# A change to a kernel

A Trainium2 kernel in raw Bass. Each change is traced through the code before it is run; then its result is given, and at the end why.

## The inputs

From the reference program:

~~~python
kernel_name = 'mk_gnn_preln_d4_gnn_r8_101bf7'
~~~

The reference program's inputs, by name, type and shape:

~~~text
x: float32 [12500, 16]
src: int32 [400000]
dst: int32 [400000]
edge_attr_16: float32 [400000, 16]
edge_attr_8: float32 [400000, 8]
edge_type_230: int32 [400000]
node_vec1: float32 [12500, 1]
L0_gnn_rel_weight: float32 [230, 16, 16]
L0_gnn_loop_weight: float32 [16, 16]
L0_gnn_rel_emb: float32 [230, 16]
L1_gnn_W_msg_tp: float32 [16, 8, 16]
L1_gnn_W_msg_lin: float32 [16, 16]
L1_gnn_W_upd_tp: float32 [16, 16, 16]
L1_gnn_W_upd_lin: float32 [16, 16]
L2_gnn_W_gcn: float32 [16, 48]
L2_gnn_W1: float32 [48, 32]
L2_gnn_b1: float32 [32]
L2_gnn_W2: float32 [32, 16]
L2_gnn_b2: float32 [16]
L3_gnn_W1: float32 [16, 256]
L3_gnn_b1: float32 [256]
L3_gnn_W2: float32 [256, 256]
L3_gnn_b2: float32 [256]
L3_gnn_root: float32 [16, 16]
L3_gnn_bias: float32 [16]
L3_gnn_gamma: float32 [16]
L3_gnn_beta: float32 [16]
~~~

## The kernel

This version passes the check below. Parts that the changes do not touch are left out, as marked.

~~~python
from contextlib import ExitStack
import concourse.bass as bass
from concourse import mybir
ALU = mybir.AluOpType
ACT = mybir.ActivationFunctionType
AX = mybir.AxisListType
F32 = mybir.dt.float32
I32 = mybir.dt.int32
BF16 = mybir.dt.bfloat16
MAX = bass.bass_isa.ReduceOp.max
ds = bass.ds
P = 128
N = 12500
E = 400000
D = 16
R = 230
DE = 8
NB = -(-N // P)
NP = NB * P
GB = 7
NG = NB // GB
G = 5
SUP = E // (P * G)
S = 5
TC = S * G
CH = SUP // S
PAIRS = CH // 2
WIN = 128
ACCN = NP + P
VW = 32
LEFT = "hmhmlh"
RIGHT = "hhmmhl"
K6 = 6 * D + 3
HROW = D + 3 * D // 2
TROW = R * D
PIECE = 2 * 368
NPIECE = TROW // PIECE
C = 0.01
SQC = 0.1
EPS = 1e-6
MIN_NORM = 1e-10
BALL_EPS = 1e-5
LN_EPS = 1e-5
NORM_MSG = 1.0 / float((D * DE) ** 0.5)
NORM_UPD = 1.0 / D
NORM_LIN = 0.25
FAST, GENERAL = "sorted", "general"
W_BANK = (2, 3, 5, 2, 3)
W_AGO = (2, 2, 5, 3, 3)
YW = D * DE
ATANH_TERMS = 10
WEIGHT_DMAS = 5 * GB + 2 * GB + 4 + 2 + 5 + 6 + 3 + 1
SEQS = [("loop", NG, GB * D, 2), ("table1", NG, GB * YW, 2), ("msg_lin", NG, GB * D, 2), ("update", NG, GB * 256, 1),
        ("upd_lin", NG, GB * D, 2), ("gcn1", NG, GB * 32, 2), ("gcn2", -(-NB // 4), 4 * D, 2),
        ("bias_w", NG, GB * D, 2), ("root", NG, GB * D, 2)]
SEQ_GROUPS = {n: g for n, g, _, _ in SEQS}
SEQ_COLS = {n: c for n, _, c, _ in SEQS}
SEQ_SLOTS = {n: s for n, _, _, s in SEQS}
SEQ = {n: sum(g for _, g, _, _ in SEQS[:i]) for i, (n, _, _, _) in enumerate(SEQS)}
def gnn_kernel(nc, t, out):
    ctx = ExitStack()
    with ctx:
        def sb(name, shape, dt=F32):
            return ctx.enter_context(nc.sbuf_tensor(name, shape, dt))
        def sem(name):
            return ctx.enter_context(nc.semaphore(name))
        def flat(a):
            return a.rearrange("p b w -> p (b w)")
        msg_tab = nc.dram_tensor("message_table", [NP * R, D], F32)
        y_tab = nc.dram_tensor("layer1_table", [NP + WIN, YW], F32)
        z_tab = nc.dram_tensor("layer2_table", [NP, D], F32)
        h_tab = nc.dram_tensor("layer3_table", [NP, HROW], F32)
        wc_dram = nc.dram_tensor("layer2_weight", [D, 32], F32)
        acc16 = [nc.dram_tensor(f"acc16_{g}", [ACCN, D], F32) for g in range(G)]
        acc32 = [nc.dram_tensor(f"acc32_{g}", [ACCN, VW], F32) for g in range(G)]
        x = sb("x", [P, NB, D])
        h = sb("h", [P, NB, D])
        src = sb("src", [P, SUP, G], I32)
        dst = sb("dst", [P, SUP, G], I32)
        tix = sb("tix", [P, SUP, G], I32)
        rel = sb("rel", [P, SUP, G])
        base_i = sb("base_i", [P, SUP + 3], I32)
        base_p = sb("base_p", [P, SUP])
# ... lines 84 to 91 left out
        part = sb("part", [P, 1])
# ... lines 93 to 96 left out
        fits = sb("fits", [P, 2])
        flag = sb("flag", [P, 1], I32)
# ... lines 99 to 108 left out
        cbd = sb("cbd", [P, GB * 32])
# ... lines 110 to 112 left out
        wc = sb("wc", [D, 32])
# ... lines 114 to 174 left out
        ps = ctx.enter_context(nc.psum_tensor("ps", [P, 8, 512], F32))
        psf = ps[:, :, :].rearrange("p b n -> p (b n)")
        cleared, consts, x_in, weights_in, idx_in, iota_done = (
            sem("cleared"), sem("consts"), sem("x_in"), sem("weights_in"), sem("idx_in"), sem("iota_done"))
        rel_in = sem("rel_in")
        base_asked, base_done = sem("base_asked"), sem("base_done")
        range_ready, range_reduced, flag_ready = sem("range_ready"), sem("range_reduced"), sem("flag_ready")
# ... lines 182 to 190 left out
        wc_done, wc_copied, wc_stored, cbd_in = sem("wc_done"), sem("wc_copied"), sem("wc_stored"), sem("cbd_in")
# ... lines 192 to 210 left out
                def s(name):
                    name = f"L{layer}_{name}"
                    if name not in loop_sems:
                        loop_sems[name] = sem(name)
                    return loop_sems[name]
# ... lines 216 to 246 left out
        def by_tile(a):
            return a.rearrange("(s p g) -> p s g", p=P, g=G)
        def by_tile_rows(a):
            return a.rearrange("(s p g) w -> p s (g w)", p=P, g=G)
        def node_rows(a):
            return a[0:NP, :].rearrange("(p b) w -> p (b w)", p=P)
        def run_chunks(eng, body, peel=False):
            if peel:
                body(0, 0, False)
                body(0, 1, False)
            with eng.Fori(int(peel), PAIRS) as k:
                body(k, 0, False)
                body(k, 1, False)
            body(PAIRS, 0, True)
        def either(eng, layer, fn):
            fit = eng.value_load(flag[0:1, 0:1], min_val=0, max_val=1)
            with eng.If(fit > 0):
                fn(loops[layer, FAST])
            with eng.Else():
                fn(loops[layer, GENERAL])
        def slot_of(par, j):
            return (S * par + j) % 2
        def slot_count(k, par, j):
            return S * k + (S * par + j) // 2 + 1
        def table_piece(par, i):
            q = 2 * ((NPIECE * par + i) % 2)
            return ps[:, q:q + 2, 0:PIECE // 2]
        def ea_blocks(par, first):
            return ea6[:, par, :, 0:4 * D].rearrange("p t (a w) -> p t a w", a=2)[:, :, :, first * D:first * D + D]
        def group_out(name, g):
            n, slots = SEQ_COLS[name], SEQ_SLOTS[name]
            first = 2 * (g % slots)
            banks = max(1, n // 448)
            if banks == 1:
                return ps[:, first, 0:n]
            return ps[:, first:first + banks, 0:448]
        def turn_out(g, cols):
            return ps[0:cols, 6 + g % 2, 0:P]
        block = ctx.enter_context(nc.Block())
        @block.sync
        def _(sp):
# ... lines 288 to 290 left out
            sp.wait_ge(cleared, 1)
            sp.dma_start(flat(x[0:last, :, :]), t["x"][0:full, :].rearrange("(p b) d -> p (b d)", b=NB)).then_inc(x_in, 16)
            sp.dma_start(flat(x[last:last + 1, 0:N - full, :]),
                         flat_x[full * D:N * D].rearrange("(a n) -> a n", a=1)).then_inc(x_in, 16)
            for tile, name in ((dst, "dst"), (src, "src"), (tix, "edge_type_230")):
                sp.dma_start(tile[:, :, :], by_tile(t[name])).then_inc(idx_in, 16)
            sp.dma_start(wt[0:D, :].rearrange("k (r o) -> k r o", o=D),
                         t["L0_gnn_rel_weight"].rearrange("r i o -> i r o")).then_inc(rel_in, 16)
            for q in range(3):
                sp.dma_start(wt[6 * D + q:6 * D + q + 1, :], t["L0_gnn_rel_emb"].rearrange("(a r) o -> a (r o)", a=1)).then_inc(rel_in, 16)
            sp.wait_ge(rel_in, 64)
            for q in range(1, 6):
                sp.dma_start(wt[D * q:D * q + D, :], wt[0:D, :]).then_inc(rel_in, 16)
            for s in t_stored:
                sp.sem_inc(s, 16)
            tdram = msg_tab[:, :].rearrange("(p b r) w -> p b (r w)", p=P, b=NB)
            with sp.Fori(0, NB // 2) as k:
                for par in range(2):
                    b = 2 * k + par
                    sp.wait_ge(t_evA, 3 * b + 4)
                    sp.wait_ge(t_evD, 2 * b + 3)
                    sp.dma_start(tdram[:, ds(b, 1), :], tbuf[:, par:par + 1, :]).then_inc(t_stored[par], 16)
            def edges(L):
                if L.dedupe:
                    sp.wait_ge(acc_cleared, L.layer + 1)
                    for g in range(G):
                        sp.dma_start(L.acc[g][:, :].rearrange("(p n) w -> p (n w)", p=P),
                                     accT[:, 0:ACCN // P * L.width]).then_inc(L.acc_zeroed, 16)
                def load_ea(k, par):
                    c = 2 * k + par
                    sp.wait_ge(L.ea_ready, c + 1)
                    sp.dma_start(ea[:, par, :, :].rearrange("p (s g) w -> p s (g w)", g=G),
                                 by_tile_rows(t["edge_attr_16"])[:, ds(S * c, S), :]).then_inc(L.ea_in[par], 16)
                def body(k, par, last):
                    c = 2 * k + par
                    if L.layer == 1:
                        sp.wait_ge(L.ea_free, c + 1)
                        sp.dma_start(ea8[:, par, :, :].rearrange("p (s g) w -> p s (g w)", g=G),
                                     by_tile_rows(t["edge_attr_8"])[:, ds(S * c, S), :]).then_inc(L.ea_in[par], 16)
                    if L.layer == 3 and not last:
                        load_ea(k + par, 1 - par)
# ... lines 332 to 336 left out
                    for j in range(S):
# ... lines 338 to 341 left out
                        if L.pick:
                            sp.dma_start(drow[:, slot, :], t["dst"][ds(s * P * G, P * G)].partition_broadcast(P))\
                              .then_inc(L.keys_in[slot], 16)
                            sp.wait_ge(L.picked, s + 1)
                            sp.dma_start(ywin[:, slot, :], y_tab[ds(bases[j + 1], WIN), :]).then_inc(L.ywin_in[slot], 16)
                if L.layer == 3:
                    load_ea(0, 0)
                if L.dedupe or L.layer == 3:
                    run_chunks(sp, body)
                if L.dedupe:
                    w = L.width * NB
                    sp.wait_ge(L.loop_done, 1)
                    for g in range(4):
                        sp.dma_start(accT[:, g * w:(g + 1) * w], node_rows(L.acc[g])).then_inc(L.acc_loaded, 16)
                    sp.wait_ge(L.agg_done, 1)
                    sp.dma_start(accT[:, 0:w], node_rows(L.acc[4])).then_inc(L.acc_loaded, 16)
            sp.wait_ge(flag_ready, 1)
            either(sp, 0, edges)
            for g in range(NG):
                sp.wait_ge(product_used, SEQ["table1"] + g + 1)
                sp.dma_start(node_rows(y_tab)[:, g * GB * YW:(g + 1) * GB * YW],
                             gout[:, (g % 2) * GB * YW:(g % 2 + 1) * GB * YW]).then_inc(y_stored[g % 2], 16)
            sp.dma_start(y_tab[NP:NP + WIN, :], ones[:, :]).then_inc(table_stored, 16)
            for s in y_stored:
                sp.wait_ge(s, 16 * (NG // 2))
# ... lines 367 to 380 left out
        def _(pool):
# ... lines 382 to 397 left out
            def before_dma():
                pool.sem_inc(pool_turn, 1)
            def edges(L):
                def gather(k, par):
                    c = 2 * k + par
                    pool.wait_ge(L.idx_staged, c + 1)
                    pool.wait_ge(L.rows_free, c + 1)
                    before_dma()
                    o = rows3 if L.layer == 3 else rows
                    for i in range(TC):
                        pool.indirect_dma_start(o[:, par, i, :], None, L.table[:, :],
                                                bass.IndirectOffsetOnAxis(ap=ibuf[:, par, i:i + 1], axis=0))\
                            .then_inc(L.gathered[par], 16)
                def gather_y(k, par, j):
                    s, slot = S * (2 * k + par) + j, slot_of(par, j)
                    pool.wait_ge(L.idx_staged, 2 * k + par + 1)
                    pool.wait_ge(L.rows_free, s + 1)
                    before_dma()
                    for g in range(G):
                        pool.indirect_dma_start(yrow[:, slot, g, :], None, L.table[:, :],
                                                bass.IndirectOffsetOnAxis(ap=ibuf[:, par, G * j + g:G * j + g + 1], axis=0))\
                            .then_inc(L.gathered[slot], 16)
# ... lines 420 to 435 left out
                def body(k, par, last):
                    if L.layer == 1:
                        for j in range(S):
# ... lines 439 to 441 left out
                            scatter(k, par, j)
                        return
                    if L.window:
                        gather(k, par)
                        return
                    if not last:
                        gather(k + par, 1 - par)
                    for j in range(S):
# ... lines 450 to 462 left out
                if L.dedupe:
                    for g in range(G):
                        pool.wait_ge(L.scattered[g], 16 * SUP)
                    pool.sem_inc(L.loop_done, 1)
            pool.wait_ge(flag_ready, 1)
# ... lines 468 to 470 left out
        def _(act):
            act.wait_ge(cleared, 1)
            small_in = lambda o, i: act.dma_start(o, i).then_inc(weights_in, 16)
            for q, name in enumerate(("L0_gnn_loop_weight", "L1_gnn_W_msg_lin", "L1_gnn_W_upd_lin", None, "L3_gnn_root")):
                w = t["L3_gnn_b2"].rearrange("(i o) -> i o", o=D) if name is None else t[name]
                for b in range(GB):
                    small_in(wbd[D * b:D * b + D, q, D * b:D * b + D], w)
            for b in range(GB):
                small_in(ybd[D * b:D * b + D, YW * b:YW * (b + 1)], t["L1_gnn_W_msg_tp"].rearrange("i j h -> i (j h)"))
                small_in(ubd[D * b:D * b + D, 256 * b:256 * (b + 1)], t["L1_gnn_W_upd_tp"].rearrange("i h k -> i (h k)"))
            for b in range(4):
                small_in(w2bd[32 * b:32 * b + 32, D * b:D * b + D], t["L2_gnn_W2"])
            with nc.allow_non_contiguous_dma(reason="768 numbers, once"):
                small_in(wgT[:, :], t["L2_gnn_W_gcn"].rearrange("i k -> k i"))
            small_in(w1g[:, :], t["L2_gnn_W1"])
            for tile, name in ((b1g, "L2_gnn_b1"), (b2g, "L2_gnn_b2"), (bias3, "L3_gnn_bias"),
                               (gamma3, "L3_gnn_gamma"), (beta3, "L3_gnn_beta")):
                small_in(tile[:, :], t[name].partition_broadcast(P))
            for q in range(6):
                small_in(w1raw[D * q:D * q + D, :], t["L3_gnn_W1"])
            for q in range(3):
                small_in(w1raw[6 * D + q:6 * D + q + 1, :], t["L3_gnn_b1"].rearrange("(a n) -> a n", a=1))
            small_in(w2x[:, :, :], t["L3_gnn_W2"].rearrange("(a k) n -> k a n", a=2))
            act.wait_ge(wc_copied, 1)
            act.dma_start(wc_dram[:, :], wc[:, :]).then_inc(wc_stored, 16)
            act.wait_ge(wc_stored, 16)
            for b in range(GB):
                act.dma_start(cbd[D * b:D * b + D, 32 * b:32 * b + 32], wc_dram[:, :]).then_inc(cbd_in, 16)
            asked = [0]
            def fn(func, o, i, scale=1.0):
                asked[0] += 1
                act.wait_ge(fn_asked, asked[0])
                act.activation(o, i, func, scale=scale).then_inc(fn_done, 1)
            fn(ACT.Sqrt, nv[1][:, :], nv[0][:, :])
            act.sem_inc(t_evA, 1)
            with act.Fori(0, NB // 2) as k:
                for par in range(2):
                    b = 2 * k + par
                    act.wait_ge(t_stored[par], 16 * k + 16)
                    for i in range(0, NPIECE, 2):
                        act.wait_ge(t_prod, NPIECE * b + i + 1)
                        act.activation(tbuf[:, par, i * PIECE:(i + 1) * PIECE].rearrange("p (a n) -> p a n", a=2),
                                       table_piece(par, i), ACT.Copy).then_inc(t_evA, 1)
            def ea_step_h(L, k, par):
                c = 2 * k + par
                act.wait_ge(L.ea_in[par], 16 * (k + 1))
                if not (isinstance(c, int) and c < 2):
                    act.wait_ge(L.ea_turned, S * (c - 1))
                x3 = ea[:, par, :, :]
                act.activation(ea_blocks(par, 0), x3.unsqueeze(2).to_broadcast([P, TC, 2, D]), ACT.Copy)
                act.activation(ea6[:, par, :, 5 * D:6 * D], x3, ACT.Copy)
                act.drain()
                act.sem_inc(L.ea_h, 1)
            def ea_step_m(L, k, par):
                act.wait_ge(L.ea_rest, 2 * (2 * k + par) + 1)
                act.activation(ea_blocks(par, 1), rest[:, :, :].unsqueeze(2).to_broadcast([P, TC, 2, D]), ACT.Copy)
                act.drain()
                act.sem_inc(L.ea_h, 1)
            def ea_step_l(L, k, par):
                act.wait_ge(L.ea_rest, 2 * (2 * k + par) + 2)
                act.activation(ea6[:, par, :, 4 * D:5 * D], rest[:, :, :], ACT.Copy).then_inc(L.ea_ready, 1)
            def edges(L):
# ... lines 533 to 538 left out
                def copy_turned(s, slot):
                    act.wait_ge(L.ea_turned, s + 1)
                    act.activation(eaT[:, slot, :], ps[0:K6, 4, 0:G * P // 2].bitcast(BF16), ACT.Copy)\
                       .then_inc(L.ea_copied, 1)
                if L.in_parts:
                    copy_turned(0, 0)
                def body(k, par, last):
# ... lines 546 to 599 left out
        def _(pe):
# ... lines 601 to 604 left out
            mm.then_inc(base_done, 1)
            pe.wait_ge(weights_in, 16 * WEIGHT_DMAS)
            pe.matmul(ps[0:D, 2, 0:32], wgT[:, :], w1g[:, :], start=True, stop=True).then_inc(wc_done, 1)
            def turn(par, n):
                pe.wait_ge(t_staged, n)
                pe.transpose(ps[0:K6, 6 + par, 0:P // 2].bitcast(BF16), stg[:, par, :], ident_b[:, :]).then_inc(t_turned, 1)
            def column(k, par, last):
                b = 2 * k + par
# ... lines 613 to 633 left out
                def turn(g):
                    a = lhs(g)
                    pe.transpose(turn_out(g, a.shape[1]), a, ident[:, :]).then_inc(turned, 1)
# ... lines 637 to 654 left out
            def group_of(a):
                return lambda g: flat(a[:, GB * g:GB * g + GB, :])
            def edges(L):
# ... lines 658 to 661 left out
                if L.pick:
                    pe.sem_inc(L.picked, 2)
                def window(k, par, j):
                    s, slot = S * (2 * k + par) + j, slot_of(par, j)
                    pe.wait_ge(L.matrix_ready, s + 1)
# ... lines 667 to 690 left out
                def pick(k, par, j):
                    s, slot = S * (2 * k + par) + j, slot_of(par, j)
                    pe.wait_ge(L.pick_ready, s + 1)
                    pe.wait_ge(L.ywin_in[slot], 16 * slot_count(k, par, j))
                    for g in range(G):
                        a = 1024 * slot + YW * g
                        mm = pe.matmul(psf[:, a:a + YW], picks[:, slot, g:G * P:G], ywin[:, slot, :], start=True, stop=True)
                    mm.then_inc(L.picked, 1)
                def turn_ea(k, par, j):
                    if j == 0:
                        pe.wait_ge(L.ea_ready, 2 * k + par + 3)
                    for q in range(G):
                        mm = pe.transpose(ps[0:K6, 4, q * P // 2:(q + 1) * P // 2].bitcast(BF16),
                                          ea6[:, par, G * j + q, :], ident_b[:, :])
                    mm.then_inc(L.ea_turned, 1)
                def hidden(k, par, i):
                    c, j, g = 2 * k + par, i // G, i % G
                    s, slot = S * c + j, slot_of(par, j)
                    if g == 0:
                        if not L.in_parts:
                            turn_ea(k, par, j)
                        pe.wait_ge(L.ea_copied, s + 1)
                    ts = (par + i) % 2
                    for a in range(2):
                        mm = pe.matmul(ps[:, ts, P * a:P * a + P], w1[:, P * a:P * a + P], eaT[:, slot, P * g:P * g + P],
                                       start=True, stop=True)
                    mm.then_inc(L.hid_done, 1)
                def edge_weights(k, par, i):
                    n = TC * (2 * k + par) + i
                    ts = (par + i) % 2
                    pe.wait_ge(L.relu_done, n + 1)
                    pe.wait_ge(L.w_used, n + 6 - W_AGO[i % G])
                    for a in range(2):
                        mm = pe.matmul(ps[:, W_BANK[i % G], 0:256], hid[:, ts, P * a:P * a + P], w2x[:, a, :],
                                       start=(a == 0), stop=(a == 1))
                    mm.then_inc(L.w_done, 1)
# ... lines 727 to 772 left out
                if L.window:
                    pe.wait_ge(L.sums_taken, SUP + 2)
                    for n in range(NB):
                        q, r = n // 14, n % 14
# ... lines 777 to 790 left out
            sequence("upd_lin", group_of(big), wbd[:, 2, :])
            pe.wait_ge(cbd_in, 16 * GB)
            either(pe, 2, edges)
            sequence("gcn1", group_of(big), cbd[:, :])
# ... lines 795 to 802 left out
        def _(dve):
            tt, ts_, stt = dve.tensor_tensor, dve.tensor_scalar, dve.scalar_tensor_tensor
            asked = [0]
            def ask(ins=None):
                dve.drain()
                dve.sem_inc(fn_asked, 1)
                asked[0] += 1
                dve.wait_ge(fn_done, asked[0])
            def total(o, i, op=ALU.add):
                dve.tensor_reduce(o, i, AX.X, op)
            def each(v, d=D):
                return v.unsqueeze(2).to_broadcast([P, v.shape[1], d])
            def squares(o, i):
                tt(agg[:, :, 0:D], i, i, ALU.mult)
                dve.drain()
                total(o, agg[:, :, 0:D])
                dve.drain()
            def layer_norm():
                total(nv[0][:, :], x[:, :, :])
                dve.drain()
                ts_(nv[0][:, :], nv[0][:, :], 1.0 / D, None, ALU.mult)
                dve.drain()
                tt(h[:, :, :], x[:, :, :], each(nv[0][:, :]), ALU.subtract)
                dve.drain()
                squares(nv[0][:, :], h[:, :, :])
                ts_(nv[0][:, :], nv[0][:, :], 1.0 / D, LN_EPS, ALU.mult, ALU.add)
                ask()
                dve.reciprocal(nv[2][:, :], nv[1][:, :])
                dve.drain()
                tt(h[:, :, :], h[:, :, :], each(nv[2][:, :]), ALU.mult)
                dve.drain()
                ts_(h[:, :, :], h[:, :, :], 0.0, None, ALU.max)
                dve.drain()
            def clipped(o, i):
                ts_(o, i, MIN_NORM, None, ALU.max)
            dve.memset(x[:, :, :], 0.0)
            dve.memset(wbd[:, :, :], 0.0)
            for tile in (ybd, ubd, cbd, w2bd):
                dve.memset(tile[:, :], 0.0)
            dve.memset(ea6[:, :, :, :], 1.0)
# ... lines 843 to 846 left out
            dve.tensor_copy(part[:, :], part_i[:, :])
            ts_(junk[:, :], part_i[:, :], float(NP), None, ALU.add)
            ts_(mask[:, :], mask_i[:, :], float(N), None, ALU.is_lt)
            dve.wait_ge(consts, 1)
# ... lines 851 to 854 left out
            for tile, letter, bias_row in ((in_h, "h", 0), (in_m, "m", 1), (in_l, "l", 2)):
# ... lines 856 to 863 left out
                dve.drain()
            def right_parts(o, w, a, b):
                dve.tensor_copy(a, w)
                dve.drain()
                tt(w, w, a, ALU.subtract)
                dve.drain()
                dve.tensor_copy(b, w)
                dve.drain()
                tt(w, w, b, ALU.subtract)
                ts_(o, a, in_h[0:K6, :], None, ALU.mult)
                dve.drain()
                stt(o, b, in_m[0:K6, :], o, ALU.mult, ALU.add)
                dve.drain()
                stt(o, w, in_l[0:K6, :], o, ALU.mult, ALU.add)
                dve.drain()
            def left_parts(x3, rest3, hm, mm_, l, h2):
                twice = [P, x3.shape[1], 2, D]
                dve.tensor_copy(hm, x3.unsqueeze(2).to_broadcast(twice))
                dve.tensor_copy(h2, x3)
                dve.drain()
                tt(rest3, x3, h2, ALU.subtract)
                dve.drain()
                dve.tensor_copy(mm_, rest3.unsqueeze(2).to_broadcast(twice))
                dve.drain()
                tt(rest3, rest3, mm_[:, :, 0, :], ALU.subtract)
                dve.drain()
                dve.tensor_copy(l, rest3)
            dve.wait_ge(idx_in, 48)
            stt(tix[:, :, :], src[:, :, :], float(R), tix[:, :, :], ALU.mult, ALU.add)
            dve.tensor_copy(rel[:, :, :], dst[:, :, :])
            dve.drain()
            dve.sem_inc(base_asked, 1)
            dve.wait_ge(base_done, 1)
            dve.memset(base_i[:, 0:1], 0)
            dve.tensor_copy(base_i[:, 1:SUP + 1], psf[:, 0:SUP])
            ts_(base_p[:, :], psf[:, 0:SUP], part[:, 0:1], None, ALU.add)
            tt(rel[:, :, :], rel[:, :, :], psf[:, 0:SUP].unsqueeze(2).to_broadcast([P, SUP, G]), ALU.subtract)
            dve.drain()
            relf = rel[:, :, :].rearrange("p s g -> p (s g)")
            dve.tensor_reduce(range_in[:, 0:1], relf, AX.X, ALU.min, negate=True)
            dve.tensor_reduce(range_in[:, 1:2], relf, AX.X, ALU.max)
            dve.drain()
            dve.sem_inc(range_ready, 1)
            dve.wait_ge(range_reduced, 1)
            ts_(fits[:, 0:1], range_all[:, 0:1], 0.5, None, ALU.is_lt)
            ts_(fits[:, 1:2], range_all[:, 1:2], WIN - 0.5, None, ALU.is_lt)
            dve.drain()
            tt(flag[:, :], fits[:, 0:1], fits[:, 1:2], ALU.mult)
            dve.drain()
            dve.sem_inc(flag_ready, 1)
            dve.wait_ge(wc_done, 1)
            dve.tensor_copy(wc[:, :], ps[0:D, 2, 0:32]).then_inc(wc_copied, 1)
            dve.wait_ge(x_in, 32)
            layer_norm()
            squares(nv[0][:, :], h[:, :, :])
            clipped(nv[0][:, :], nv[0][:, :])
            dve.drain()
            ts_(nv[0][:, :], nv[0][:, :], C, None, ALU.mult)
            dve.drain()
            ts_(nv[1][:, :], nv[0][:, :], 1.0 / (2 * ATANH_TERMS + 1), 1.0 / (2 * ATANH_TERMS - 1), ALU.mult, ALU.add)
            dve.drain()
            for n in range(ATANH_TERMS - 2, -1, -1):
                tt(nv[1][:, :], nv[1][:, :], nv[0][:, :], ALU.mult)
                dve.drain()
                ts_(nv[1][:, :], nv[1][:, :], 1.0 / (2 * n + 1), None, ALU.add)
                dve.drain()
            tt(htan[:, :, :], h[:, :, :], each(nv[1][:, :]), ALU.mult)
            dve.drain()
            blocks = htan6[:, :, 0:4 * D].rearrange("p b (a w) -> p b a w", a=2)
            dve.memset(htan6[:, :, 6 * D:K6], 1.0)
            left_parts(htan[:, :, :], big[:, :, :], blocks[:, :, :, 0:D], blocks[:, :, :, D:2 * D],
                       htan6[:, :, 4 * D:5 * D], htan6[:, :, 5 * D:6 * D])
            dve.wait_ge(rel_in, 16 * 9)
            right_parts(wt6, wt, accT[0:K6, 0:TROW // 2].bitcast(BF16), accT[0:K6, TROW // 2:TROW].bitcast(BF16))
            dve.wait_ge(weights_in, 16 * WEIGHT_DMAS)
            right_parts(w1[:, :], w1raw[:, :], accT[0:K6, 0:128].bitcast(BF16), accT[0:K6, 128:256].bitcast(BF16))
            def stage(par, b):
                dve.tensor_copy(stg[:, par, :].unsqueeze(1), htan6[:, ds(b, 1), :]).then_inc(t_staged, 1)
                dve.wait_ge(t_turned, b + 1)
                dve.tensor_copy(lt[:, par, :], ps[0:K6, 6 + par, 0:P // 2].bitcast(BF16)).then_inc(t_lhs, 1)
            def column(k, par, last):
                b = 2 * k + par
                if not last:
                    stage(1 - par, b + 1)
                dve.wait_ge(t_stored[par], 16 * k + 16)
                for i in range(1, NPIECE, 2):
                    dve.wait_ge(t_prod, NPIECE * b + i + 1)
                    dve.tensor_copy(tbuf[:, par, i * PIECE:(i + 1) * PIECE].rearrange("p (a n) -> p a n", a=2),
                                    table_piece(par, i)).then_inc(t_evD, 1)
# ... lines 953 to 961 left out
            def edges(L):
                if L.gathers:
                    dve.sem_inc(L.rows_free, 2)
                if L.layer == 1:
                    dve.sem_inc(L.ea_free, 2)
                if L.window:
                    dve.sem_inc(L.sums_taken, 2)
                else:
                    dve.sem_inc(L.keys_free, 2)
                if L.layer == 3:
                    dve.sem_inc(L.w_used, 5)
                def stage_idx(k, par):
                    c = 2 * k + par
                    dve.tensor_copy(ibuf[:, par, :].rearrange("p (s g) -> p s g", g=G),
                                    L.idx[:, ds(S * c, S), :]).then_inc(L.idx_staged, 1)
                def onehots(k, par, j):
                    s, slot = S * (2 * k + par) + j, slot_of(par, j)
                    dve.wait_ge(L.sums_done, s + 1)
                    tt((onehot_b if L.in_parts else onehot)[:, slot, :, :], iota[:, :].unsqueeze(1).to_broadcast([P, G, WIN]),
                       rel[:, ds(s, 1), :].rearrange("p a g -> p (a g)").unsqueeze(2).to_broadcast([P, G, WIN]),
                       ALU.is_equal).then_inc(L.matrix_ready, 1)
                def add_window(k, par, j, base):
                    s, slot = S * (2 * k + par) + j, slot_of(par, j)
                    dve.wait_ge(L.sums_done, s + 3)
                    kk = 3 * VW if L.in_parts else VW
                    o = accT[0:kk, ds(base, WIN)]
                    tt(o, o, ps[0:kk, 6 + slot, 0:WIN], ALU.add)
                    dve.drain()
                    dve.sem_inc(L.sums_taken, 1)
                def compare(k, par, j):
                    s, slot = S * (2 * k + par) + j, slot_of(par, j)
                    dve.wait_ge(L.keys_in[slot], 16 * (2 if L.pick else 1) * slot_count(k, par, j))
                    if L.pick:
                        dve.wait_ge(L.picked, s + 1)
                        ts_(picks[:, slot, :], drow[:, slot, :], base_p[:, ds(s, 1)], None, ALU.is_equal)\
                            .then_inc(L.pick_ready, 1)
                    dve.wait_ge(L.sums_done, s + 1)
# ... lines 999 to 1003 left out
                def key_of(s):
                    return L.key[:, ds(s, 1), :].rearrange("p a g -> p (a g)")
                def place(k, par, j):
                    s, slot = S * (2 * k + par) + j, slot_of(par, j)
                    dve.wait_ge(L.sums_taken, s + 3)
                    dve.wait_ge(L.slot_done, s + 1)
                    n = G * L.step
                    powers = summed[:, slot, D:n:D + 1] if L.layer == 1 else summed[:, slot, n:n + G]
                    ts_(cnt[:, :], powers, pow_i[:, 1:2].bitcast(F32), 2.5, ALU.mult, ALU.is_lt)
                    ts_(keyd[:, :], key_of(s), junk[:, 0:1], None, ALU.subtract)
                    dve.drain()
                    tt(keyd[:, :], cnt[:, :], keyd[:, :], ALU.mult)
                    dve.drain()
                    ts_(idx2[:, slot, :], keyd[:, :], junk[:, 0:1], None, ALU.add)
                    dve.drain()
                    dve.sem_inc(L.idx2_ready, 1)
                def values0(k, par):
# ... lines 1021 to 1027 left out
                    dve.drain()
                    clipped(sv[0][:, :], n2)
                    dve.drain()
                    dve.sem_inc(L.norm_asked, 1)
# ... lines 1032 to 1073 left out
                def values3(k, par, j, between=lambda g: None):
                    s, slot = S * (2 * k + par) + j, slot_of(par, j)
                    for g in range(G):
                        dve.wait_ge(L.w_done, G * s + g + 1)
                        tt(work[:, 256 * g:256 * g + 256].rearrange("p (i o) -> p i o", o=D),
                           ps[:, W_BANK[g], 0:256].rearrange("p (i o) -> p i o", o=D),
                           rows3[:, par, G * j + g, 0:D].unsqueeze(2).to_broadcast([P, D, D]), ALU.mult).then_inc(L.w_used, 1)
                        between(g)
                    dve.drain()
                    products = work[:, :].rearrange("p (g i o) -> p g o i", i=D, o=D)
                    if L.in_parts:
                        total(msg[:, :, :], products)
                        dve.drain()
                        dve.wait_ge(L.sums_done, s + 1)
                        v = [vparts[:, slot, :, q, 0:D] for q in range(3)]
                        dve.tensor_copy(v[0], msg[:, :, :])
                        dve.drain()
                        tt(msg[:, :, :], msg[:, :, :], v[0], ALU.subtract)
                        dve.drain()
                        dve.tensor_copy(v[1], msg[:, :, :])
                        dve.drain()
                        tt(v[2], msg[:, :, :], v[1], ALU.subtract).then_inc(L.vals_ready, 1)
                    else:
                        total(vals[:, par, G * j:G * j + G, 0:D], products)
                        dve.tensor_copy(vals[:, par, G * j:G * j + G, D:2 * D], rows3[:, par, G * j:G * j + G, 0:D])
                        dve.drain()
                        dve.sem_inc(L.vals_ready, 1)
                    if j == S - 1:
                        if L.in_parts:
                            dve.wait_ge(L.x_ready, S * (2 * k + par) + S)
                        dve.sem_inc(L.rows_free, 1)
                def ea_rest_h(k, par):
                    dve.wait_ge(L.ea_h, 2 * (2 * k + par) + 1)
                    tt(rest[:, :, :], ea[:, par, :, :], ea6[:, par, :, 0:D], ALU.subtract).then_inc(L.ea_rest, 1)
                def ea_rest_m(k, par):
                    dve.wait_ge(L.ea_h, 2 * (2 * k + par) + 2)
                    tt(rest[:, :, :], rest[:, :, :], ea6[:, par, :, D:2 * D], ALU.subtract).then_inc(L.ea_rest, 1)
                def body(k, par, last):
                    c = 2 * k + par
                    if L.gathers and not last:
                        stage_idx(k + par, 1 - par)
                    if L.window:
                        _, bases = nc.values_load_multi_w_load_instructions(
                            base_i[0:1, ds(S * c, S + 1)], engines=[dve.engine], min_val=0, max_val=NP)
                    if L.layer == 1:
                        dve.wait_ge(L.ea_in[par], 16 * (k + 1))
                    else:
                        dve.wait_ge(L.gathered[par], 16 * TC * (k + 1))
                    if L.layer == 0:
                        values0(k, par)
                    if L.layer == 2:
                        dve.tensor_copy(vals[:, par, :, 0:D], rows[:, par, :, :])
                        dve.drain()
                        dve.sem_inc(L.vals_ready, S)
                        dve.sem_inc(L.rows_free, 1)
                    for j in range(S if L.in_parts else 0):
                        def between(g):
                            if g == 0:
                                onehots(k, par, j)
                            if g == 3 and j:
                                add_window(k, par, j - 1, bases[j])
                            elif g == 3 and not (isinstance(k, int) and k + par == 0):
                                add_window(k - 1 + par, 1 - par, S - 1, bases[0])
                            if g == 2 and not last and j in (1, 2):
                                (ea_rest_h if j == 1 else ea_rest_m)(k + par, 1 - par)
                        values3(k, par, j, between)
                    if L.in_parts:
                        return
                    for j in range(S):
                        if L.window:
                            onehots(k, par, j)
                        elif L.layer != 1:
                            compare(k, par, j)
                        elif j < S - 1:
                            compare(k, par, j + 1)
                        elif not last:
                            compare(k + par, 1 - par, 0)
                        if L.layer == 1:
                            values1(k, par, j)
                            if j:
                                place(k, par, j - 1)
                            elif not (isinstance(c, int) and c == 0):
                                place(k - 1 + par, 1 - par, S - 1)
                        if L.layer == 3:
                            values3(k, par, j)
                            if not last and j in (1, 2):
                                (ea_rest_h if j == 1 else ea_rest_m)(k + par, 1 - par)
                        if L.dedupe and L.layer != 1:
                            place(k, par, j)
                        if L.window and j:
                            add_window(k, par, j - 1, bases[j])
                    if L.window:
                        add_window(k, par, S - 1, bases[S])
                if L.gathers:
                    stage_idx(0, 0)
                if L.layer == 1:
                    compare(0, 0, 0)
                if L.layer == 3:
                    ea_rest_h(0, 0)
                    ea_rest_m(0, 0)
                run_chunks(dve, body, peel=L.layer == 1 or L.in_parts)
                if L.in_parts:
                    _, bases = nc.values_load_multi_w_load_instructions(
                        base_i[0:1, SUP:SUP + 1], engines=[dve.engine], min_val=0, max_val=NP)
                    add_window(PAIRS, 0, S - 1, bases[0])
                if L.layer == 1:
                    place(PAIRS, 0, S - 1)
                if L.window:
                    for q in range(NB // 14):
                        dve.wait_ge(L.loop_done, q + 1)
                        dve.tensor_copy(flat(agg[:, 14 * q:14 * q + 14, :]), ps[:, q % 2, 0:14 * VW]).then_inc(L.agg_done, 1)
                    dve.drain()
                else:
                    w = L.width * NB
                    o = agg[:, :, 0:L.width]
                    parts = [accT[:, i * w:(i + 1) * w].rearrange("p (b w) -> p b w", b=NB) for i in range(4)]
                    dve.wait_ge(L.acc_loaded, 64)
                    tt(o, parts[0], parts[1], ALU.add)
# ... lines 1192 to 1200 left out
            def begin_edges():
                dve.memset(accT[:, :], 0.0)
                dve.drain()
                dve.sem_inc(acc_cleared, 1)
            def sequence(name, lhs_cols, use):
# ... lines 1206 to 1208 left out
                def copy(g):
                    dve.wait_ge(turned, base + g + 1)
                    dve.tensor_copy(xt[0:lhs_cols(g), g % 2, :], turn_out(g, lhs_cols(g))).then_inc(turn_copied, 1)
# ... lines 1212 to 1219 left out
                dve.drain()
            cols7 = lambda g: GB * D
            def into(tile, scale=1.0, add=None):
                def use(g, o):
                    dest = flat(tile[:, GB * g:GB * g + GB, :])
                    if add is None:
                        ts_(dest, o, scale, None, ALU.mult)
                    else:
                        stt(dest, o, scale, flat(add[:, GB * g:GB * g + GB, :]), ALU.mult, ALU.add)
                return use
            begin_edges()
# ... lines 1231 to 1306 left out
            def to_table(g, o):
                if g >= 2:
                    dve.wait_ge(y_stored[g % 2], 16 * (g // 2))
                dve.tensor_copy(gout[:, (g % 2) * 896:(g % 2 + 1) * 896].rearrange("p (a n) -> p a n", a=2), o)
# ... lines 1311 to 1320 left out
            def update(g, o):
                s = htan[:, GB * g:GB * g + GB, :].rearrange("p b h -> p (b h)")
                w = gout[:, :]
                for q in range(4):
                    tt(w[:, 448 * q:448 * (q + 1)].rearrange("p (a k) -> p a k", k=D),
                       o[:, q, :].rearrange("p (a k) -> p a k", k=D),
                       s[:, 28 * q:28 * (q + 1)].unsqueeze(2).to_broadcast([P, 28, D]), ALU.mult)
                dve.drain()
                total(big[:, GB * g:GB * g + GB, :], w.rearrange("p (b h k) -> p b k h", h=D, k=D))
# ... lines 1330 to 1349 left out
            def relu_bias(g, o):
                hidden = agg[:, GB * g:GB * g + GB, :]
                tt(hidden, o.rearrange("p (b k) -> p b k", b=GB), b1g[:, :].unsqueeze(1).to_broadcast([P, GB, 32]), ALU.add)
                dve.drain()
                ts_(hidden, hidden, 0.0, None, ALU.max)
            sequence("gcn1", cols7, relu_bias)
            def residual(g, o):
                n = min(4, NB - 4 * g)
                tt(htan[:, 4 * g:4 * g + n, :], o[:, 0:n * D].rearrange("p (b k) -> p b k", k=D),
                   b2g[:, :].unsqueeze(1).to_broadcast([P, n, D]), ALU.add)
# ... lines 1360 to 1387 left out
            def batch_sum(n, i):
                tt(htan[:, :, :], i, each(mask[:, :]), ALU.mult)
                dve.drain()
                total(bn[:, 2 * n, :], htan[:, :, :].rearrange("p b d -> p d b"))
                dve.drain()
                dve.sem_inc(bn_asked, 1)
                dve.wait_ge(bn_done, n + 1)
                ts_(bn[:, 1, :], ps[:, n, 0:D], 1.0 / N, None, ALU.mult)
                dve.drain()
            def every(v):
                return v.unsqueeze(1).to_broadcast([P, NB, D])
# ... lines 1399 to 1417 left out
_INS = ["x", "src", "dst", "edge_attr_16", "edge_attr_8", "edge_type_230", "node_vec1",
# ... lines 1419 to 1423 left out
def kernel(**inputs):
# ... lines 1425 to 1430 left out
    for name in _INS:
        a = _np.ascontiguousarray(inputs[name])
        arrays[f"in_{name}"] = a
        args[name] = nc.dram_tensor(f"in_{name}", a.shape, _mybir.dt.from_np(a.dtype), kind="ExternalInput").ap()
    out = nc.dram_tensor("out_x", (N, D), F32, kind="ExternalOutput").ap()
# ... lines 1436 to 1439 left out
~~~

## The check

Each version is built for the chip and then run in the instruction-level simulator with its race detector on. The run must end, and the outputs must be finite and agree with the reference within bounds. A version can fail by a data race, a semaphore race, a deadlock, NaN or inf, wrong values, a read of memory that it has not written, or a refusal by the build. The simulator fills memory that was never written with NaN and refuses most reads of bytes that still belong to an earlier tile.

## Change 1, to the kernel above

~~~diff
--- before.py
+++ after.py
@@ -491,17 +491,17 @@
             for q in range(3):
                 small_in(w1raw[6 * D + q:6 * D + q + 1, :], t["L3_gnn_b1"].rearrange("(a n) -> a n", a=1))
             small_in(w2x[:, :, :], t["L3_gnn_W2"].rearrange("(a k) n -> k a n", a=2))
-            act.wait_ge(wc_copied, 1)
-            act.dma_start(wc_dram[:, :], wc[:, :]).then_inc(wc_stored, 16)
-            act.wait_ge(wc_stored, 16)
-            for b in range(GB):
-                act.dma_start(cbd[D * b:D * b + D, 32 * b:32 * b + 32], wc_dram[:, :]).then_inc(cbd_in, 16)
             asked = [0]
             def fn(func, o, i, scale=1.0):
                 asked[0] += 1
                 act.wait_ge(fn_asked, asked[0])
                 act.activation(o, i, func, scale=scale).then_inc(fn_done, 1)
             fn(ACT.Sqrt, nv[1][:, :], nv[0][:, :])
+            act.wait_ge(wc_copied, 1)
+            act.dma_start(wc_dram[:, :], wc[:, :]).then_inc(wc_stored, 16)
+            act.wait_ge(wc_stored, 16)
+            for b in range(GB):
+                act.dma_start(cbd[D * b:D * b + D, 32 * b:32 * b + 32], wc_dram[:, :]).then_inc(cbd_in, 16)
             act.sem_inc(t_evA, 1)
             with act.Fori(0, NB // 2) as k:
                 for par in range(2):
@@ -888,31 +888,6 @@
                 tt(rest3, rest3, mm_[:, :, 0, :], ALU.subtract)
                 dve.drain()
                 dve.tensor_copy(l, rest3)
-            dve.wait_ge(idx_in, 48)
-            stt(tix[:, :, :], src[:, :, :], float(R), tix[:, :, :], ALU.mult, ALU.add)
-            dve.tensor_copy(rel[:, :, :], dst[:, :, :])
-            dve.drain()
-            dve.sem_inc(base_asked, 1)
-            dve.wait_ge(base_done, 1)
-            dve.memset(base_i[:, 0:1], 0)
-            dve.tensor_copy(base_i[:, 1:SUP + 1], psf[:, 0:SUP])
-            ts_(base_p[:, :], psf[:, 0:SUP], part[:, 0:1], None, ALU.add)
-            tt(rel[:, :, :], rel[:, :, :], psf[:, 0:SUP].unsqueeze(2).to_broadcast([P, SUP, G]), ALU.subtract)
-            dve.drain()
-            relf = rel[:, :, :].rearrange("p s g -> p (s g)")
-            dve.tensor_reduce(range_in[:, 0:1], relf, AX.X, ALU.min, negate=True)
-            dve.tensor_reduce(range_in[:, 1:2], relf, AX.X, ALU.max)
-            dve.drain()
-            dve.sem_inc(range_ready, 1)
-            dve.wait_ge(range_reduced, 1)
-            ts_(fits[:, 0:1], range_all[:, 0:1], 0.5, None, ALU.is_lt)
-            ts_(fits[:, 1:2], range_all[:, 1:2], WIN - 0.5, None, ALU.is_lt)
-            dve.drain()
-            tt(flag[:, :], fits[:, 0:1], fits[:, 1:2], ALU.mult)
-            dve.drain()
-            dve.sem_inc(flag_ready, 1)
-            dve.wait_ge(wc_done, 1)
-            dve.tensor_copy(wc[:, :], ps[0:D, 2, 0:32]).then_inc(wc_copied, 1)
             dve.wait_ge(x_in, 32)
             layer_norm()
             squares(nv[0][:, :], h[:, :, :])
@@ -937,6 +912,31 @@
             right_parts(wt6, wt, accT[0:K6, 0:TROW // 2].bitcast(BF16), accT[0:K6, TROW // 2:TROW].bitcast(BF16))
             dve.wait_ge(weights_in, 16 * WEIGHT_DMAS)
             right_parts(w1[:, :], w1raw[:, :], accT[0:K6, 0:128].bitcast(BF16), accT[0:K6, 128:256].bitcast(BF16))
+            dve.wait_ge(idx_in, 48)
+            stt(tix[:, :, :], src[:, :, :], float(R), tix[:, :, :], ALU.mult, ALU.add)
+            dve.tensor_copy(rel[:, :, :], dst[:, :, :])
+            dve.drain()
+            dve.sem_inc(base_asked, 1)
+            dve.wait_ge(base_done, 1)
+            dve.memset(base_i[:, 0:1], 0)
+            dve.tensor_copy(base_i[:, 1:SUP + 1], psf[:, 0:SUP])
+            ts_(base_p[:, :], psf[:, 0:SUP], part[:, 0:1], None, ALU.add)
+            tt(rel[:, :, :], rel[:, :, :], psf[:, 0:SUP].unsqueeze(2).to_broadcast([P, SUP, G]), ALU.subtract)
+            dve.drain()
+            relf = rel[:, :, :].rearrange("p s g -> p (s g)")
+            dve.tensor_reduce(range_in[:, 0:1], relf, AX.X, ALU.min, negate=True)
+            dve.tensor_reduce(range_in[:, 1:2], relf, AX.X, ALU.max)
+            dve.drain()
+            dve.sem_inc(range_ready, 1)
+            dve.wait_ge(range_reduced, 1)
+            ts_(fits[:, 0:1], range_all[:, 0:1], 0.5, None, ALU.is_lt)
+            ts_(fits[:, 1:2], range_all[:, 1:2], WIN - 0.5, None, ALU.is_lt)
+            dve.drain()
+            tt(flag[:, :], fits[:, 0:1], fits[:, 1:2], ALU.mult)
+            dve.drain()
+            dve.sem_inc(flag_ready, 1)
+            dve.wait_ge(wc_done, 1)
+            dve.tensor_copy(wc[:, :], ps[0:D, 2, 0:32]).then_inc(wc_copied, 1)
             def stage(par, b):
                 dve.tensor_copy(stg[:, par, :].unsqueeze(1), htan6[:, ds(b, 1), :]).then_inc(t_staged, 1)
                 dve.wait_ge(t_turned, b + 1)
@@ -980,6 +980,8 @@
                     tt((onehot_b if L.in_parts else onehot)[:, slot, :, :], iota[:, :].unsqueeze(1).to_broadcast([P, G, WIN]),
                        rel[:, ds(s, 1), :].rearrange("p a g -> p (a g)").unsqueeze(2).to_broadcast([P, G, WIN]),
                        ALU.is_equal).then_inc(L.matrix_ready, 1)
+                def base_before(s):
+                    return dve.value_load(base_i[0:1, ds(s, 1)], min_val=0, max_val=NP)
                 def add_window(k, par, j, base):
                     s, slot = S * (2 * k + par) + j, slot_of(par, j)
                     dve.wait_ge(L.sums_done, s + 3)
@@ -1112,7 +1114,7 @@
                     c = 2 * k + par
                     if L.gathers and not last:
                         stage_idx(k + par, 1 - par)
-                    if L.window:
+                    if L.window and not L.in_parts:
                         _, bases = nc.values_load_multi_w_load_instructions(
                             base_i[0:1, ds(S * c, S + 1)], engines=[dve.engine], min_val=0, max_val=NP)
                     if L.layer == 1:
@@ -1131,9 +1133,9 @@
                             if g == 0:
                                 onehots(k, par, j)
                             if g == 3 and j:
-                                add_window(k, par, j - 1, bases[j])
+                                add_window(k, par, j - 1, base_before(S * c + j))
                             elif g == 3 and not (isinstance(k, int) and k + par == 0):
-                                add_window(k - 1 + par, 1 - par, S - 1, bases[0])
+                                add_window(k - 1 + par, 1 - par, S - 1, base_before(S * c))
                             if g == 2 and not last and j in (1, 2):
                                 (ea_rest_h if j == 1 else ea_rest_m)(k + par, 1 - par)
                         values3(k, par, j, between)
@@ -1173,9 +1175,7 @@
                     ea_rest_m(0, 0)
                 run_chunks(dve, body, peel=L.layer == 1 or L.in_parts)
                 if L.in_parts:
-                    _, bases = nc.values_load_multi_w_load_instructions(
-                        base_i[0:1, SUP:SUP + 1], engines=[dve.engine], min_val=0, max_val=NP)
-                    add_window(PAIRS, 0, S - 1, bases[0])
+                    add_window(PAIRS, 0, S - 1, base_before(SUP))
                 if L.layer == 1:
                     place(PAIRS, 0, S - 1)
                 if L.window:
~~~

### Trace

1. Hunks in order.
   - Act: the `wc_copied`, `wc_stored`, `cbd` group moves behind the first `fn(ACT.Sqrt, ...)` and stays before `act.sem_inc(t_evA, 1)`.
   - DVE: the block from `dve.wait_ge(idx_in, 48)` to `.then_inc(wc_copied, 1)` leaves its place before `layer_norm()`.
   - DVE: the same block returns after `right_parts(w1...)`, before `stage`. It writes tix, rel, base_i, base_p, range_in, fits, flag and wc, and reads PSUM banks 0 to 2.
   - `base_before(s)` is added, a one-element `dve.value_load` of base_i.
   - The multi-load in `body` is limited to `L.window and not L.in_parts`.
   - The two in-loop `add_window` calls take `base_before(S * c + j)` and `base_before(S * c)`.
   - The tail call takes `base_before(SUP)`.

2. Can the two moves form a cycle? DVE now meets x_in 32, then `ask()`, whose `fn_asked` reaches 1. Act has issued its weight DMAs and stands at `act.wait_ge(fn_asked, asked[0])` with value 1, so it runs Sqrt and raises `fn_done` to 1. Had Act kept its old order it would have waited for `wc_copied`, which DVE raises only later; the Act hunk removes that cycle.

3. Next DVE waits. `rel_in` 16*9 = 144: SP issues 1 + 3 loads, waits 64, then issues 5 copies, total 9, with no wait on the moved block in between. `weights_in` needs 16 * WEIGHT_DMAS, all issued by Act before Sqrt. Counting: 35 + 14 + 4 + 2 + 5 + 6 + 3 + 1 = 70, and the printed calls give the same 70. DVE gets through.

4. Then `base_asked` rises. PE's head is partly left out, but it ends in `mm.then_inc(base_done, 1)`, then waits for weights_in and raises `wc_done`. DVE copies wc and raises `wc_copied`; Act stores wc, waits 16, and issues 7 cbd copies. PE asks for `cbd_in` 112 only before layer 2. Pool's range code is unseen; range_ready and range_reduced keep their order relative to one another. No printed line makes layer_norm depend on Pool's later work.

5. Does the later `t_evA` starve anything? SP waits `3 * b + 4`, which for b = 0 is 4: one from the increment and three from the pieces i = 0, 2, 4. NPIECE = 3680/736 = 5, so the even pieces number three. Act reaches them after wc. SP's `flag_ready` wait comes after this table loop, and flag_ready rises before stage. Closed.

6. PSUM: SUP = 400000/640 = 625, so psf[:, 0:625] is banks 0 and 1; wc is bank 2. Could table matmuls overwrite banks 0 to 3 while DVE still reads them? PE must first pass `pe.wait_ge(t_staged, n)`, and DVE raises t_staged only in `stage`, behind the block in its strict FIFO. The base reads are followed by drains before flag_ready. The wc read of bank 2 is followed only by stage: DVE must wait for `t_turned` and copy lt before a table product can be made from it. No conflict shows; `column` on PE is partly hidden.

7. Could the moved block meet another reader or writer? `right_parts` scratches accT, `left_parts` scratches big, and squares uses agg; none is named in the block. rel, base_i and tix were already live across these steps, so an overlay of them with wt6, htan6 or agg would have destroyed them before as well. The layer code reads them after `flag_ready` or later in DVE order. part, junk and mask are written before both positions.

8. Base indices. base_i[0] = 0 and base_i[s+1] holds window s. Chunk c = 0, j = 1: old bases[1] is index 1, and new `S * c + j` is 1. c = 1, j = 0: index 5, window 4, matching old bases[0]. Middle k = 30, par = 1: c = 61, j = 3 gives 308, window 307, which is add_window's s = 305 + 2. Last body c = 124, j = 4 gives 624, window 623. Tail: index 625, window 624. base_i has 628 columns, so every read is in bounds.

9. Does any in_parts path still use `bases`? `bases[S]` and `bases[j]` in the second loop come after `if L.in_parts: return`, and the window case without parts still loads them. `base_before` is a sibling inside `edges`. c is defined at the top of body.

10. Is the load legal and ordered? `eng.value_load(flag[0:1, 0:1], ...)` shows the form; `ds(s, 1)` with a loop expression appears on rel, and the old multi-load sliced base_i dynamically. base_i was written by DVE and drained long before, with no later writer. Values lie within 0 to NP = 12544. Each body needs at most five loads instead of six, each used immediately.

11. Weighing: no cycle, stale read or wrong index appears. The riskiest new access is the dynamic one-element load in the loop, closed by the equal indices of step 8 and the drain after base_i's write. The remaining risks are hidden Pool and PE lines and the builder's handling of the load. The forecast is a pass.

Verdict before the run: it passes the check (chance of passing: 86 in 100).

### Result

The version passed the check.

## Why change 1 passed

A near version deadlocked:

~~~text
DeadlockException: Deadlock detected!
simulate(): machine quiescent with 21 timeline(s) still parked — deadlock:
  Core 0: DVE waits for ACT, ACT waits for DVE.
  The program has branches, so an instruction said to be still to come may never run.
  Core 0: DVE is stuck at I-13741 (Reciprocal, kernel.py:830): fn_done (Sem113) is 0 and must be >= 1. ACT I-7658 (Activation, kernel.py:503) would add 1, but comes 9 instructions after I-7648, where ACT is stuck; 10 more instructions would add to it.
[cut]
~~~

From that version to this one:

~~~diff
--- before.py
+++ after.py
@@ -492,9 +492,4 @@
                 small_in(w1raw[6 * D + q:6 * D + q + 1, :], t["L3_gnn_b1"].rearrange("(a n) -> a n", a=1))
             small_in(w2x[:, :, :], t["L3_gnn_W2"].rearrange("(a k) n -> k a n", a=2))
-            act.wait_ge(wc_copied, 1)
-            act.dma_start(wc_dram[:, :], wc[:, :]).then_inc(wc_stored, 16)
-            act.wait_ge(wc_stored, 16)
-            for b in range(GB):
-                act.dma_start(cbd[D * b:D * b + D, 32 * b:32 * b + 32], wc_dram[:, :]).then_inc(cbd_in, 16)
             asked = [0]
             def fn(func, o, i, scale=1.0):
@@ -503,4 +498,9 @@
                 act.activation(o, i, func, scale=scale).then_inc(fn_done, 1)
             fn(ACT.Sqrt, nv[1][:, :], nv[0][:, :])
+            act.wait_ge(wc_copied, 1)
+            act.dma_start(wc_dram[:, :], wc[:, :]).then_inc(wc_stored, 16)
+            act.wait_ge(wc_stored, 16)
+            for b in range(GB):
+                act.dma_start(cbd[D * b:D * b + D, 32 * b:32 * b + 32], wc_dram[:, :]).then_inc(cbd_in, 16)
             act.sem_inc(t_evA, 1)
             with act.Fori(0, NB // 2) as k:
~~~

The move could most easily have broken at the square root inside `layer_norm()`. DVE runs `ask()` there: it adds 1 to `fn_asked` and waits for `fn_done`. In the new order DVE raises `wc_copied` only after that call. Act must therefore run `fn(ACT.Sqrt, nv[1][:, :], nv[0][:, :])` before `act.wait_ge(wc_copied, 1)`, and this version places it so. After it DVE passes its `rel_in` and `weights_in` waits, reaches `wc_copied`, and Act goes on.

The near version keeps the `wc_copied` group ahead of the square root on Act. Its message reports DVE stuck at the Reciprocal with `fn_done` 0, and the Activation that would add 1 behind I-7648, where Act is stuck. That stuck point is likely the wait for `wc_copied`, since those lines are all that differ. The rule comes from the code and the message: each engine takes its stream in order, and each waited for an increment further down the other's stream.

The base loads also keep their meaning. `base_before(S * c + j)` reads the entry that `bases[j]` read, and `base_before(SUP)` reads the last one. The value is written and drained before `flag_ready`.

On a chip. No chip run of this version is shown, and a pass in the simulator leaves that open.

The trace in hindsight. The forecast was right. Step 2 decided it: it placed Act's square root against DVE's `ask()` and named the cycle that the old Act order would have formed, which the near version's message shows. Recounted: 70 weight DMAs, 9 `rel_in` DMAs for 144, 7 `cbd_in` DMAs for 112, 5 pieces with three even, and entries 308, 624 and 625 for windows 307, 623 and 624. Step 4 rested on left-out Pool and PE lines, step 6 partly on the hidden `column`. Step 7 rested on left-out buffer declarations and did not name `src` and `dst`, whose first reads also moved. The pass settles, for the simulator, these doubts and the one about the builder's handling of the one-element load.

To carry over. When a block that raises a semaphore moves behind a request-and-reply exchange with another engine, check that the other engine's wait for that semaphore also stands behind its reply.
